# Reordered start-up of a cross-attention kernel: earlier context-weight loads and context products, one PSUM bank for the context scale/shift rows, and selectable engines for normalising and scaling

A Trainium2 kernel in Tile, reviewed for correctness before it was run.

## The reference

~~~python
import numpy as np
import jax
import jax.numpy as jnp
def _softmax(x, axis=-1):
    return jax.nn.softmax(x, axis=axis)
def _gelu(x):
    return jax.nn.gelu(x, approximate=True)
def _silu(x):
    return jax.nn.silu(x)
def _sigmoid(x):
    return jax.nn.sigmoid(x)
def _layernorm(x, axis=-1, eps=1e-05):
    m = jnp.mean(x, axis=axis, keepdims=True)
    v = jnp.var(x, axis=axis, keepdims=True)
    return (x - m) / jnp.sqrt(v + eps)
def _scatter_add(tgt, idx, src, axis=0):
    return tgt.at[idx].add(src)
def _segment_sum(src, seg, n):
    return jax.ops.segment_sum(src, seg, n)
kernel_name = 'mk_pixart_seq_d1_seqx_r2_67aa4b'
def setup_inputs(seed: int=0):
    np.random.seed(seed)
    _w = jnp.asarray
    def _rec_inputs():
        import jax
        import jax.numpy as jnp
        _rk = jax.random.key(seed)
        x = -0.0003929 + 0.9999 * jax.random.normal(jax.random.fold_in(_rk, 1), (16, 1024, 512), jnp.float32)
        _lenS = 1024 - jax.random.randint(jax.random.fold_in(_rk, 7), (16,), 0, max(1, 1024 // 4) + 1, jnp.int32)
        _lenS2 = 64 - jax.random.randint(jax.random.fold_in(_rk, 8), (16,), 0, max(1, 64 // 4) + 1, jnp.int32)
        _ctx_1024P = jax.random.normal(jax.random.fold_in(_rk, 11), (16, 16, 512), jnp.float32)
        _ctx_1024c = jax.random.dirichlet(jax.random.fold_in(_rk, 511), 0.3 * jnp.ones((16,), jnp.float32), (16, 64))
        _ctx_1024t = jnp.einsum('bsk,bkd->bsd', _ctx_1024c, _ctx_1024P)
        _ctx_1024t = _ctx_1024t * jax.lax.rsqrt(jnp.mean(jnp.square(_ctx_1024t)) + 1e-12) * 0.953939
        ctx_1024 = -1.39393e-06 + 0.999914 * (_ctx_1024t + 0.3 * jax.random.normal(jax.random.fold_in(_rk, 611), (16, 64, 512), jnp.float32))
        cond_1024 = -0.00920427 + 1.00102 * jax.random.normal(jax.random.fold_in(_rk, 12), (16, 512), jnp.float32)
        return (x, ctx_1024, cond_1024)
    x, ctx_1024, cond_1024 = _rec_inputs()
    def _L0_xcond_setup():
        import jax, jax.numpy as jnp
        import numpy as np
        EPS = 1e-05
        def _ada_ln(x, c, W_ss, b_ss):
            mu = jnp.mean(x, axis=-1, keepdims=True)
            var = jnp.mean((x - mu) ** 2, axis=-1, keepdims=True)
            h = (x - mu) / jnp.sqrt(var + EPS)
            ss = jax.nn.silu(c) @ W_ss + b_ss
            scale, bias = jnp.split(ss, 2, axis=-1)
            return (1.0 + scale)[:, None, :] * h + bias[:, None, :]
        key = jax.random.key(seed)
        ks = jax.random.split(key, 12)
        B, Lq, Lkv, H = (8, 1024, 256, 512)
        s = 0.02
        return {'x_q': jax.random.normal(ks[0], (B, Lq, H), jnp.float32), 'x_kv': jax.random.normal(ks[1], (B, Lkv, H), jnp.float32), 't_vec': jax.random.normal(ks[2], (B, H), jnp.float32), 'Wq': jax.random.normal(ks[3], (H, H), jnp.float32) * s, 'bq': jnp.zeros((H,), jnp.float32), 'Wkv': jax.random.normal(ks[4], (H, 2 * H), jnp.float32) * s, 'bkv': jnp.zeros((2 * H,), jnp.float32), 'Wp': jax.random.normal(ks[5], (H, H), jnp.float32) * s, 'bp': jnp.zeros((H,), jnp.float32), 'Wss_q': jax.random.normal(ks[6], (H, 2 * H), jnp.float32) * s, 'bss_q': jnp.zeros((2 * H,), jnp.float32), 'Wss_kv': jax.random.normal(ks[7], (H, 2 * H), jnp.float32) * s, 'bss_kv': jnp.zeros((2 * H,), jnp.float32)}
    _L0_xcond_all = _L0_xcond_setup()
    _L0_xcond_in = {k: v for k, v in _L0_xcond_all.items() if k in ('Wq', 'bq', 'Wkv', 'bkv', 'Wp', 'bp', 'Wss_q', 'bss_q', 'Wss_kv', 'bss_kv')}
    del _L0_xcond_all
    return {'x': x, 'ctx_1024': ctx_1024, 'cond_1024': cond_1024, 'L0_xcond_Wq': _L0_xcond_in['Wq'], 'L0_xcond_bq': _L0_xcond_in['bq'], 'L0_xcond_Wkv': _L0_xcond_in['Wkv'], 'L0_xcond_bkv': _L0_xcond_in['bkv'], 'L0_xcond_Wp': _L0_xcond_in['Wp'], 'L0_xcond_bp': _L0_xcond_in['bp'], 'L0_xcond_Wss_q': _L0_xcond_in['Wss_q'], 'L0_xcond_bss_q': _L0_xcond_in['bss_q'], 'L0_xcond_Wss_kv': _L0_xcond_in['Wss_kv'], 'L0_xcond_bss_kv': _L0_xcond_in['bss_kv']}
def reference(x, ctx_1024, cond_1024, L0_xcond_Wq, L0_xcond_bq, L0_xcond_Wkv, L0_xcond_bkv, L0_xcond_Wp, L0_xcond_bp, L0_xcond_Wss_q, L0_xcond_bss_q, L0_xcond_Wss_kv, L0_xcond_bss_kv):
    import jax
    import jax.numpy as jnp
    def _L0_xcond_ref(x_q, x_kv, t_vec, Wq, bq, Wkv, bkv, Wp, bp, Wss_q, bss_q, Wss_kv, bss_kv):
        import jax, jax.numpy as jnp
        import numpy as np
        EPS = 1e-05
        def _ada_ln(x, c, W_ss, b_ss):
            mu = jnp.mean(x, axis=-1, keepdims=True)
            var = jnp.mean((x - mu) ** 2, axis=-1, keepdims=True)
            h = (x - mu) / jnp.sqrt(var + EPS)
            ss = jax.nn.silu(c) @ W_ss + b_ss
            scale, bias = jnp.split(ss, 2, axis=-1)
            return (1.0 + scale)[:, None, :] * h + bias[:, None, :]
        B, Lq, H = x_q.shape
        Lkv = x_kv.shape[1]
        nh = 16
        dh = H // nh
        xq = _ada_ln(x_q, t_vec, Wss_q, bss_q)
        xkv = _ada_ln(x_kv, t_vec, Wss_kv, bss_kv)
        q = (xq @ Wq + bq).reshape(B, Lq, nh, dh)
        kv = (xkv @ Wkv + bkv).reshape(B, Lkv, 2, nh, dh)
        k = kv[:, :, 0]
        v = kv[:, :, 1]
        scores = jnp.einsum('bqhd,bkhd->bhqk', q, k) / jnp.sqrt(jnp.float32(dh))
        attn = jax.nn.softmax(scores, axis=-1)
        out = jnp.einsum('bhqk,bkhd->bqhd', attn, v).reshape(B, Lq, H)
        return x_q + (out @ Wp + bp)
    x = _L0_xcond_ref(x, ctx_1024, cond_1024, L0_xcond_Wq, L0_xcond_bq, L0_xcond_Wkv, L0_xcond_bkv, L0_xcond_Wp, L0_xcond_bp, L0_xcond_Wss_q, L0_xcond_bss_q, L0_xcond_Wss_kv, L0_xcond_bss_kv)
    return x
_drawn_inputs = setup_inputs
def setup_inputs(seed=0):
    import zlib
    import numpy as np
    out = dict(_drawn_inputs(seed))
    spreads = {'L0_xcond_bq': (0.0, 2.0),
     'L0_xcond_bkv': (0.0, 0.1),
     'L0_xcond_bp': (0.0, 0.1),
     'L0_xcond_bss_q': (0.0, 0.8),
     'L0_xcond_bss_kv': (0.0, 0.341)}
    factors = {'L0_xcond_Wq': 6.191, 'L0_xcond_Wss_q': 8.0}
    for name, (base, spread) in spreads.items():
        noise = np.random.default_rng([zlib.crc32(name.encode()), seed]).standard_normal(out[name].shape)
        drawn = base * np.exp(spread * noise) if base else spread * noise
        out[name] = jnp.asarray(drawn.astype(out[name].dtype))
    for name, factor in factors.items():
        out[name] = (out[name] * factor).astype(out[name].dtype)
    return out
~~~

## The kernel before

This version passed the check below.

Parts that the change does not touch are left out, as marked.

~~~python
import math
from contextlib import ExitStack
import concourse.bass as bass
import concourse.tile as tile
from concourse import mybir
from concourse._compat import with_exitstack
from concourse.masks import make_identity
F32 = mybir.dt.float32
AF = mybir.ActivationFunctionType
ALU = mybir.AluOpType
AX = mybir.AxisListType
PSUM = bass.MemoryType.PSUM
P = 128
EPS = 1e-5
@with_exitstack
def cross_attention_block(
    ctx: ExitStack,
    tc: tile.TileContext,
    x: bass.AP,
    context: bass.AP,
    cond: bass.AP,
    w_q: bass.AP,
# ... lines 23 to 28 left out
    b_ss_q: bass.AP,
    w_ss_kv: bass.AP,
    b_ss_kv: bass.AP,
    out: bass.AP,
):
    nc = tc.nc
    B, LQ, H = x.shape
    LKV = context.shape[1]
    NH = 16
    DH = H // NH
    NC = H // P
    HPC = P // DH
    TB = 512
    NT = TB // P
    BPB = LQ // TB
    NB = B * BPB
    NJ = TB // 32
    HK = LKV // 2
    SCALE = 1.0 / math.sqrt(DH)
    assert H == 512 and 2 * LKV == P and BPB == 2 and NC == 4 and HPC == 4 and B == 16
    const = ctx.enter_context(tc.tile_pool(name="const", bufs=1))
    xpool = ctx.enter_context(tc.tile_pool(name="xpool", bufs=2))
    hpool = ctx.enter_context(tc.tile_pool(name="hpool", bufs=1))
    qpool = ctx.enter_context(tc.tile_pool(name="qpool", bufs=2))
    big = ctx.enter_context(tc.tile_pool(name="big", bufs=1))
    rpool = ctx.enter_context(tc.tile_pool(name="rpool", bufs=1))
    opool = ctx.enter_context(tc.tile_pool(name="opool", bufs=1))
    kvpool = ctx.enter_context(tc.tile_pool(name="kvpool", bufs=1))
    wpool = ctx.enter_context(tc.tile_pool(name="wpool", bufs=1))
    dram = ctx.enter_context(tc.tile_pool(name="dram", bufs=2, space=bass.MemoryType.DRAM))
    small = ctx.enter_context(tc.tile_pool(name="small", bufs=3))
    ps_s = ctx.enter_context(tc.tile_pool(name="ps_s", bufs=2, space=PSUM))
    ps_m = ctx.enter_context(tc.tile_pool(name="ps_m", bufs=1, space=PSUM))
# ... lines 62 to 64 left out
    def bank(name, k=None):
        if k is None:
            k = ring.pop(0)
            ring.append(k)
        return ps_m.tile([P, TB], F32, tag=f"mm{k}", name=name)
    early = opool.tile([P, NC, TB], F32, tag="ot", name="early").rearrange("p c n -> p (c n)")
# ... lines 71 to 80 left out
    GROUPS = {"A": 0, "B": 1}
    PER = B // len(GROUPS)
    def load_x(i, ts=None):
        t = x_tiles[i] if ts and ts[0] else xpool.tile([P, NT, H], F32, tag="x", name=f"x_{i}")
# ... lines 85 to 88 left out
        else:
            src = rows_of(x, i)
        if ts is None:
            nc.sync.dma_start(t, src)
        else:
            for k in ts:
                nc.sync.dma_start(t[:, k, :], src[:, k, :])
        x_tiles[i] = t
    def load_residual(i):
        tag = "r" if i < NB - 1 else "x"
        r = xpool.tile([P, NT, H], F32, tag=tag, name=f"r_{i}")
# ... lines 100 to 102 left out
    SS_HOMES = {
        ("kv", 0): (big, "big0"),
        ("kv", 1): (big, "big1"),
        ("q", 0): (rpool, "spread"),
        ("q", 1): (qpool, "wq"),
    }
    def load_scale_shift(name, w, j, h):
        if h == 0:
            pool, tag = SS_HOMES[name, j]
            w_ss[name, j] = pool.tile([P, NC, H], F32, tag=tag, name=f"wss_{name}_{j}")
# ... lines 113 to 117 left out
    NBR = 6 * NC
# ... lines 119 to 124 left out
    w_k_sb = big.tile([P, NC, H], F32, tag="big3", name="w_k_sb")
    wv_sums = xpool.tile([P, 4, NC // 2, H // 2], F32, tag="r", name="wv_sums")
    w_v_sb = xpool.tile([P, NC, H], F32, tag="r", name="w_v_sb")
    def load_context_weights(j, m, k):
        t = (w_k_sb, w_v_sb)[j]
        half = H // 2
        at = j * H + m * half
# ... lines 132 to 135 left out
    w_q_sb = const.tile([P, NC, H], F32, name="w_q_sb")
    def load_query_weights():
        nc.sync.dma_start(w_q_sb, w_q.rearrange("(c p) o -> p c o", p=P))
    b_v_sb = opool.tile([P, H], F32, tag="s1", name="b_v_sb")
# ... lines 140 to 142 left out
    b_p_sb = const.tile([P, H], F32, name="b_p_sb")
    w_p_sb = const.tile([P, NC, H], F32, name="w_p_sb")
# ... lines 145 to 148 left out
    ident = const.tile([P, P], F32, name="ident")
    make_identity(nc, ident)
    load_biases()
    eps_sb = const.tile([P, 1], F32, name="eps_sb")
    nc.vector.memset(eps_sb, EPS)
    ln_half = const.tile([P, 1], F32, name="ln_half")
    nc.vector.memset(ln_half, -math.log(2.0))
    BW = 32
    WARM = 36
    silu_t = early_tile(P, NC * BW).rearrange("p (c b) -> p c b", c=NC)
    nc.vector.memset(silu_t, 0.0)
    pc = bank("pc", 0)
    for c in range(NC):
        nc.tensor.transpose(
# ... lines 163 to 165 left out
    den = early_tile(P, NC * B).rearrange("p (c b) -> p c b", c=NC)
    nc.scalar.activation(den, pcv, AF.Exp, scale=-1.0)
    nc.vector.tensor_scalar_add(den, den, 1.0)
    nc.vector.reciprocal(den, den)
    nc.vector.tensor_tensor(silu_t[:, :, :B], pcv, den, ALU.mult)
    bias_t = const.tile([P, NBR], F32, name="bias_t")
    bq_t = bias_t[:, 4 * NC : 5 * NC]
    bk_t = bias_t[:, 5 * NC : 6 * NC]
    def biases():
        pb = bank("pb", 1)
        nc.tensor.transpose(pb[:, :NBR], brow, ident[:NBR, :NBR])
        nc.vector.tensor_copy(bias_t, pb[:, :NBR])
        ones = bias_t[:, : 4 * NC].rearrange("p (n h c) -> p n h c", n=2, h=2)[:, :, 0, :]
        nc.vector.tensor_scalar_add(ones, ones, 1.0)
    ss, pss_tiles = {}, {}
    spares = {}
    def spare(name, half):
        if half == 0:
            spares[name] = ps_s.tile([P, 2, TB], F32, tag="s", name=name)
        return spares[name][:, half, :]
    def scale_shift_rows(name, h, e):
        if h == 0 and e == 0:
            pss_tiles[name] = [bank(f"ps{k}_kv", 2 + k) if name == "kv" else spare("ss_q", k) for k in range(2)]
        pss = pss_tiles[name][0]
        for c in range(NC):
            for p in (2 * e, 2 * e + 1):
                nc.tensor.matmul(
                    pss[32 * p : 32 * p + 32, h * P : (h + 1) * P],
                    lhsT=silu_t[:, c, :],
                    rhs=w_ss[name, h][:, c, p * P : (p + 1) * P],
                    start=(c == 0),
                    stop=(c == NC - 1),
                    skip_group_check=True,
                )
    ssr = {}
    def scale_shift_taken(name, h, n=1):
        ssr[name, h] = early_tile(P, n * P)
        nc.vector.tensor_copy(ssr[name, h], pss_tiles[name][0][:, h * P : (h + n) * P])
    def scale_shift(name, off, h, n=1):
        rows = ssr.pop((name, h))
        pst = pss_tiles[name][1]
        if h == 0:
            ss[name] = const.tile([P, 2 * NC, BW], F32, name=f"ss_{name}")
# ... lines 209 to 213 left out
        for j in range(h, h + n):
            both_ = ss[name].rearrange("p (e j c) b -> p e j c b", e=2, j=2)[:, :, j]
            bias = bias_t[:, off : off + 2 * NC].rearrange("p (e j c) -> p e j c", e=2, j=2)
            nc.vector.tensor_tensor(
                both_,
                pst[:, j * P : (j + 1) * P].rearrange("p (e c b) -> p e c b", e=2, c=2),
                bias[:, :, j].unsqueeze(3).to_broadcast([P, 2, 2, BW]),
                ALU.add,
            )
    def row_stats(mv, r):
        bs = small.tile([P, 6], F32, tag="bs", name="bs")
        nc.vector.bn_stats(bs, r)
        nc.vector.bn_aggr(mv, bs)
    def rstd_of(mv, n, apart):
        rstd = small.tile([P, 2, n], F32, tag="rstdq", name="rstdq")
        work = small.tile([P, 4, n], F32, tag="workq", name="workq")
        half, w, ve, minus = (work[:, k, :] for k in range(4))
        mean, var = mv[:, :, 0], mv[:, :, 1]
        nc.scalar.activation(half, var, AF.Ln, bias=eps_sb)
        nc.scalar.activation(half, half, AF.Exp, scale=-0.5, bias=ln_half)
        if apart:
            nc.scalar.activation(w, half, AF.Square, scale=2.0)
            nc.scalar.activation(ve, var, AF.Identity, bias=eps_sb)
            nc.scalar.mul(minus, mean, -1.0)
            nc.gpsimd.tensor_tensor(w, ve, w, ALU.mult)
            nc.gpsimd.tensor_scalar(w, w, -1.0, 3.0, ALU.mult, ALU.add)
            nc.gpsimd.tensor_tensor(rstd[:, 0, :], w, half, ALU.mult)
            nc.gpsimd.tensor_tensor(rstd[:, 1, :], rstd[:, 0, :], minus, ALU.mult)
        else:
            tt = nc.vector.scalar_tensor_tensor
            tt(w, half, -4.0, half, ALU.mult, ALU.mult)
            tt(w, var, EPS, w, ALU.add, ALU.mult)
            tt(rstd[:, 0, :], w, 3.0, half, ALU.add, ALU.mult)
            tt(rstd[:, 1, :], rstd[:, 0, :], -1.0, mean, ALU.mult, ALU.mult)
        return rstd
    q_mv, q_rstd = {}, {}
    def q_stats(i, ts=range(NT)):
        if ts[0] == 0:
            q_mv[i] = small.tile([P, NT, 2], F32, tag="mvq", name=f"mvq_{i}")
        for t in ts:
            row_stats(q_mv[i][:, t, :], x_tiles[i][:, t, :])
    def q_scale(i, h=None):
        if h is None:
            q_rstd[i] = rstd_of(q_mv.pop(i), NT, True)
        else:
            q_rstd[i, h] = rstd_of(q_mv[i][:, 2 * h : 2 * h + 2], 2, False)
    def normalise(dst, src, rstd, j):
        nc.scalar.activation(
            dst, src, AF.Identity, bias=rstd[:, 1, j : j + 1], scale=rstd[:, 0, j : j + 1]
        )
    def hidden(i, ts):
        for t in ts:
            row = x_tiles[i][:, t, :]
            if i != "A":
                normalise(row, row, q_rstd[i], t)
                continue
            rstd, j = q_rstd[i, t // 2], t % 2
            if j == 0:
                nc.vector.tensor_scalar(
                    row, row, rstd[:, 0, j : j + 1], rstd[:, 1, j : j + 1], ALU.mult, ALU.add
                )
            else:
                normalise(row, row, rstd, j)
    def residual(i, ts=range(NT)):
        for t in ts:
            nc.gpsimd.tensor_add(r_tiles[i][:, t, :], r_tiles[i][:, t, :], b_p_sb)
    k_tiles, v_tiles = {}, {}
    xt_tiles, qt_tiles, ht_tiles = {}, {}, {}
    def turn(i, ts):
        if ts[0] == 0:
            ht_tiles[i] = hpool.tile([P, 4, NC, NT, 32], F32, tag="ht", name=f"ht_{i}")
        for t in ts:
            nc.vector.transpose(
                ht_tiles[i][:, :, :, t, :].rearrange("p k c b -> p c k b"),
                x_tiles[i][:, t, :].rearrange("p (c k b) -> p c k b", c=NC, k=4),
            )
        if ts[-1] == NT - 1:
            x_tiles.pop(i)
    def features_tile(i):
        if i in GROUPS:
            pool, tag = (big, "big0") if i == "A" else (qpool, "vb")
            t = pool.tile([P, NC, TB], F32, tag=tag, name=f"xk_{i}", bufs=1)
        else:
            t = qpool.tile([P, 4, NC, NT * 32], F32, tag="xt", name=f"xt_{i}")
        xt_tiles[i] = t
        return t
    def move(i, two=False, ks=range(4)):
        if ks[0] == 0:
            features_tile(i)
        ht, xt = ht_tiles[i], xt_tiles[i]
        if ks[-1] == 3:
            ht_tiles.pop(i)
        for k in ks:
            for g in range(4):
                (nc.gpsimd if two and g % 2 else nc.sync).dma_start(
                    xt[32 * k : 32 * k + 32, g],
                    ht[32 * g : 32 * g + 32, k].rearrange("p c t b -> p c (t b)"),
                )
    def turned_features(i, t):
        if t == 0:
            features_tile(i)
        if t < 2:
            spares[i, t] = ps_s.tile([P, 2, TB], F32, tag="s", name=f"pxk_{i}_{t}")
# ... lines 317 to 323 left out
    turned = {}
    def modulated(i, k, n, eng):
        t = 2 * n if eng is nc.vector else 2 * n + 1
        for c in (2 * k, 2 * k + 1):
            for j in range(2):
# ... lines 329 to 331 left out
                dst = xt_tiles[i][:, c, t * P + j * LKV : t * P + (j + 1) * LKV]
                scale = ss["kv"][:, c, b : b + 1]
                shift = ss["kv"][:, NC + c, b : b + 1]
                if eng is nc.vector:
                    eng.tensor_scalar(dst, src, scale, shift, ALU.mult, ALU.add)
                else:
                    eng.activation(dst, src, AF.Identity, scale=scale, bias=shift)
    pxt = []
    def turned_products():
        features_tile(0)
        pxt.extend(spare(f"pxt_{c // 2}", c % 2) for c in range(NC))
        for t in range(NT):
            for c in range(NC):
                nc.tensor.transpose(
                    pxt[c][:, t * P : (t + 1) * P], x_tiles[0][:, t, c * P : (c + 1) * P], ident
                )
        x_tiles.pop(0)
    def turned_scaled(c):
        nc.scalar.activation(
            xt_tiles[0][:, :, c].rearrange("p g (t b) -> p t g b", t=NT),
            pxt[c].rearrange("p (t g b) -> p t g b", t=NT, g=4),
            AF.Identity,
            scale=ss["q"][:, c, 0:1],
            bias=ss["q"][:, NC + c, 0:1],
        )
    def scale_features(i, cs=range(NC)):
        xt, b = xt_tiles[i], i // BPB
        for c in cs:
            nc.scalar.activation(
                xt[:, :, c, :],
                xt[:, :, c, :],
                AF.Identity,
                scale=ss["q"][:, c, b : b + 1],
                bias=ss["q"][:, NC + c, b : b + 1],
            )
    HO, HT, HC = H // 2, TB // 2, NC // 2
    wsums, xsums = {}, {}
    def column_half(w, m, k):
        return w[:, k * HC : (k + 1) * HC, m * HO : (m + 1) * HO]
    def column_sums(name, w, tile_, steps=range(4), eng=nc.gpsimd):
        t = wsums[name] = tile_
        for k in steps:
            a, b, op = (
                (column_half(w, 1, 0), column_half(w, 1, 1), ALU.add),
                (t[:, 0], column_half(w, 0, 0), ALU.subtract),
                (column_half(w, 0, 0), column_half(w, 1, 0), ALU.subtract),
                (column_half(w, 0, 1), t[:, 1], ALU.subtract),
            )[k]
            eng.tensor_tensor(t[:, k], a, b, op)
    def feature_half(i, k, n):
        if i in GROUPS:
            return xt_tiles[i][:, k * HC : (k + 1) * HC, n * HT : (n + 1) * HT]
        return xt_tiles[i][:, 2 * n : 2 * n + 2, k * HC : (k + 1) * HC, :]
    def feature_sums(i, eng=nc.gpsimd, steps=range(4)):
        if i in GROUPS:
            if i not in xsums:
                pool, tag = (big, "big1") if i == "A" else (opool, "ot")
                xsums[i] = pool.tile([P, 4, HC, HT], F32, tag=tag, name=f"xk_sums_{i}")
        else:
            if "q" not in xsums:
                xsums["q"] = qpool.tile([P, 4, 2, HC, P], F32, tag="wq", name="xt_sums")
# ... lines 393 to 395 left out
        for k in steps:
# ... lines 397 to 401 left out
            )[k]
            eng.tensor_tensor(dst, a, b, ALU.subtract)
    CONTEXT_BANKS = {
        ("A", "k"): (0, 1),
# ... lines 406 to 410 left out
    def operands(i, name, n):
        w, ws, t = {"q": w_q_sb, "k": w_k_sb, "v": w_v_sb}[name], wsums.get(name), xsums.get(i)
        return {
            1: lambda: (column_half(w, 0, 0), feature_half(i, 0, 0)),
# ... lines 415 to 421 left out
    def seven(i, name, n, banks):
# ... lines 423 to 425 left out
        if new:
            qa[name, k] = bank(f"p{name}_{i}_{n}", banks[k])
        acc_ = qa[name, k]
        for m in range(2):
# ... lines 430 to 446 left out
    def seed(i, name, banks):
        qa[name, 1] = bank(f"p{name}_{i}_2", banks[1])
        nc.scalar.copy(qa[name, 1], qa[name, 0])
    OUTS = {1: (0, 0, 0), 2: (1, 0, 0), 6: (0, 1, 0), 7: (1, 1, 1), 3: (0, 0, 1)}
    ADDS = {2: (1, 0, 0), 5: (0, 1, 1), 4: (1, 1, 0)}
# ... lines 452 to 462 left out
    def query_out(i, n):
        k, m, h = OUTS[n]
        if n == 2:
            qt_tiles[i] = qpool.tile([P, NC, TB], F32, tag="qt", name=f"qt_{i}", bufs=1)
        for o in (2 * m, 2 * m + 1):
            src, dst = places(qt_tiles[i], "q", h, k, o)
            nc.scalar.activation(dst, src, AF.Identity, bias=bq_t[:, o : o + 1])
    def query_added(i, n):
        k, m, h = ADDS[n]
        for o in (2, 3):
            src, dst = places(qt_tiles[i], "q", h, k, o)
            nc.vector.tensor_tensor(dst, src, dst, ALU.add)
    K_all = {g: kvpool.tile([P, NC, TB], F32, tag=f"K{g}", name=f"K_{g}") for g in GROUPS}
    V_all = {g: kvpool.tile([P, PER, 2, P], F32, tag=f"V{g}", name=f"V_{g}") for g in GROUPS}
# ... lines 477 to 480 left out
    def key_out(i, n):
        k, m, h = OUTS[n]
        for o in (2 * m, 2 * m + 1):
            src = qa["k", k][:, o % 2 * HT : (o % 2 + 1) * HT]
            dst = K_all[i][:, o, h * HT : (h + 1) * HT]
            nc.scalar.activation(dst, src, AF.Identity, bias=bk_t[:, o : o + 1])
    def key_added(i, n):
        k, m, h = ADDS[n]
        src = qa["k", k].rearrange("p (o n) -> p o n", o=2)
        dst = K_all[i][:, 2 * m : 2 * m + 2, h * HT : (h + 1) * HT]
        nc.vector.tensor_tensor(dst, src, dst, ALU.add)
    stages = {}
    def value_places(i, m, h, k):
        if i not in stages:
            stages[i] = wpool.tile([P, NT, H], F32, tag="WT", name=f"stage_{i}")
        dst = stages[i][:, 2 * h : 2 * h + 2, m * HO : (m + 1) * HO]
        return qa["v", k].rearrange("p (t f) -> p t f", t=2), dst
    def value_out(i, n):
        k, m, h = OUTS[n]
        src, dst = value_places(i, m, h, k)
        b = b_v_sb[:, m * HO : (m + 1) * HO]
        nc.vector.tensor_tensor(dst, src, b.unsqueeze(1).to_broadcast([P, 2, HO]), ALU.add)
    def value_added(i, n):
        k, m, h = ADDS[n]
        src, dst = value_places(i, m, h, k)
        nc.vector.tensor_tensor(dst, src, dst, ALU.add)
    def value_move(i, cs):
        alone = PER - 1 if i == "B" else None
        for c in cs:
            m = c // 2
            cols = slice(c * P, (c + 1) * P)
            for j in range(2):
                ts = list(range(NT))
                if alone is not None and alone % 2 == j:
                    ts.remove(alone // 2)
                nc.sync.dma_start(
                    V_all[i][64 * m : 64 * m + 64, 2 * ts[0] + j : 2 * ts[-1] + j + 1 : 2, c % 2, :],
                    stages[i][j * LKV : (j + 1) * LKV, ts[0] : ts[-1] + 1, cols],
                )
            for z in range(2 if alone is not None else 0):
                at = alone % 2 * LKV + z * HK
                nc.sync.dma_start(
                    V_all[i][32 * c : 32 * c + 32, alone, z, :],
                    stages[i][at : at + HK, alone // 2, cols],
                )
    def context_product(i, name, n):
        seven(i, name, n, CONTEXT_BANKS[i, name])
    def context_out(i, name, n):
        if i != "A" and n == 1:
            seed(i, name, CONTEXT_BANKS[i, name])
# ... lines 531 to 538 left out
    def score_products(i, z):
        kt, qt = k_tiles[i // BPB], qt_tiles[i]
        pss = [ps_s.tile([P, 2, TB], F32, tag="s", name=f"ps_{i}_{z}_{e}") for e in range(2)]
# ... lines 542 to 551 left out
        if z == 0:
            m_tiles[i] = small.tile([P, 2, HPC, NJ], F32, tag="m2", name=f"m2_{i}")
        if i < NB - 1:
            pool, tag = big, f"big{i % 2 * 2 if z == 0 else 1}"
        else:
            pool, tag = ((hpool, "ht"), (qpool, "xt"))[z]
        s_tiles[i, z] = pool.tile([P, HPC, TB], F32, tag=tag, name=f"s_{i}_{z}")
        s_banks[i, z] = pss
# ... lines 560 to 577 left out
    def spread(i, src, name, other=False):
        if other:
            t = qpool.tile([P, 4, NC, NT * 32], F32, tag="xt", name=name)
            t = t.rearrange("p g c n -> p (g c n)")
        else:
            t = rpool.tile([P, HPC * TB], F32, tag="spread", name=name)
# ... lines 584 to 586 left out
    def maxima(i):
        m = small.tile([P, HPC * NJ], F32, tag="m", name=f"m_{i}")
        both(m, m_tiles.pop(i), ALU.max)
        mb_tiles[i] = spread(i, m, f"mb_{i}", other=i == NB - 1)
    def subtract(i, eng=nc.gpsimd, zs=(0, 1)):
        for z in zs:
            eng.tensor_tensor(s_tiles[i, z], s_tiles[i, z], mb_tiles[i], ALU.subtract)
    l_tiles = {}
    raw_tiles = {}
    def weights(i, z):
        s = p = s_tiles[i, z]
        if z == 1 and paired(i):
            raw_tiles[i] = s
            p = s_tiles[i, z] = big.tile([P, HPC, TB], F32, tag="big3", name=f"p_{i}")
# ... lines 601 to 612 left out
    def sums(i, z):
        if z == 0:
            l_tiles[i] = small.tile([P, 2, HPC, NJ], F32, tag="l2", name=f"l2_{i}", bufs=1)
# ... lines 616 to 623 left out
    def inverse(i):
        v = small.tile([P, HPC * NJ], F32, tag="v", name=f"v_{i}")
        both(v, l_tiles.pop(i), ALU.add)
        nc.vector.reciprocal(v, v)
        vb_tiles[i] = spread(i, v, f"vb_{i}", other=i == NB - 1)
    def divide(i, eng=nc.gpsimd):
        vb = vb_tiles.pop(i)
        for z in range(2):
            eng.tensor_tensor(s_tiles[i, z], s_tiles[i, z], vb, ALU.mult)
    sum_tiles, lt_tiles, vt_rows = {}, {}, {}
    def total(i):
        if 0 < i < NB - 2:
            t = qpool.tile([P, HPC, TB], F32, tag="vb", name=f"sum_{i}", bufs=1)
        else:
            pool, tag = (xpool, "x") if i else (big, "big2")
            t = pool.tile([P, HPC, TB], F32, tag=tag, name=f"sum_{i}")
        nc.gpsimd.tensor_tensor(t, s_tiles[i, 0], s_tiles[i, 1], ALU.add)
        sum_tiles[i] = t
    def row_total(i):
        lt_tiles[i] = small.tile([P, HPC, NJ], F32, tag="lt", name=f"lt_{i}")
        nc.vector.tensor_reduce(
            lt_tiles[i],
            sum_tiles.pop(i).rearrange("p r (j a) -> p r j a", a=32),
            AX.X,
            ALU.add,
            apply_transpose=True,
        )
    def halves_total(i):
        lt_tiles[i] = small.tile([P, HPC, NJ], F32, tag="lt", name=f"lt_{i}")
        both(lt_tiles[i].rearrange("p r j -> p (r j)"), l_tiles.pop(i), ALU.add)
    def inverse_rows(i):
        lt = lt_tiles.pop(i)
        nc.vector.reciprocal(lt, lt)
        v = small.tile([P, NC, NJ], F32, tag="vr", name=f"vr_{i}")
        d = dram.tile([NC, 32, HPC, NJ], F32, tag="lt", name=f"ltd_{i}")
# ... lines 659 to 662 left out
    def spread_rows(i):
        v = vt_rows.pop(i).rearrange("p c j -> p (c j)")
        t = qpool.tile([P, NC, TB], F32, tag="vb", name=f"vb_{i}", bufs=1)
# ... lines 666 to 669 left out
    def divided(i):
        vb = vb_tiles.pop(i)
        pool, tag = (big, "big2") if i == NB - 2 else (opool, "ot")
        ot = pool.tile([P, NC, TB], F32, tag=tag, name=f"ot_{i}")
        ot_tiles[i] = ot
        po = po_tiles.pop(i)
        for e in range(len(po)):
            if len(po) == NC:
                nc.vector.tensor_tensor(ot[:, e, :], po[e], vb[:, e, :], ALU.mult)
            else:
                cs = slice(2 * e, 2 * e + 2)
                nc.vector.tensor_tensor(ot[:, cs, :], po[e], vb[:, cs, :], ALU.mult)
    po_tiles, ot_tiles = {}, {}
    def mix(i, apart=True, ks=(None,) * NC):
        vt = v_tiles[i // BPB]
        if apart:
            pairs = [ps_s.tile([P, 2, TB], F32, tag="s", name=f"po_{i}_{e}") for e in range(2)]
            po = [pairs[c // 2][:, c % 2, :] for c in range(NC)]
            po_tiles[i] = pairs
        else:
            po = [bank(f"po_{i}_{c}", ks[c]) for c in range(NC)]
            po_tiles[i] = po
        for z in range(2):
            p = s_tiles.pop((i, z))
            if paired(i):
                for r in range(HPC):
                    for g in range(2):
# ... lines 697 to 703 left out
                        )
                continue
            for r in range(HPC):
                for c in range(NC):
# ... lines 708 to 715 left out
    def mixed(i, es=(0, 1)):
        if es[0] == 0:
            if i == NB - 2:
                ot = hpool.tile([P, 4, NC, NT, 32], F32, tag="ht", name=f"ot_{i}")
                ot_tiles[i] = ot.rearrange("p k c t b -> p k (c t b)")
            else:
                ot_tiles[i] = opool.tile([P, NC, TB], F32, tag="ot", name=f"ot_{i}")
# ... lines 723 to 728 left out
    def project(i, t, later=False):
        pp = bank(f"pp_{i}_{t}")
        for c in range(NC):
            nc.tensor.matmul(
# ... lines 733 to 750 left out
    def weight_sums():
        tt = nc.gpsimd.tensor_tensor
        WT = wt[0] = wpool.tile([P, 4, HC, HO], F32, tag="WT", name="WT")
        tt(WT[:, 0], half_weights(0, 1), half_weights(1, 1), ALU.add)
        tt(WT[:, 1], WT[:, 0], half_weights(0, 0), ALU.subtract)
        tt(WT[:, 2], half_weights(0, 0), half_weights(0, 1), ALU.subtract)
        tt(WT[:, 3], half_weights(1, 0), WT[:, 1], ALU.subtract)
    b_first, b_second = b_p_sb[:, :HO], b_p_sb[:, HO:]
    b_diff = const.tile([P, HO], F32, name="b_diff")
# ... lines 760 to 764 left out
    def biased(i, k):
        b = b_first if k == 2 else b_diff
        k = acc_bank(i, 1 if k == 2 else 7)
        acc[k] = bank(f"pp_{i}_{k}", k)
        b = b.unsqueeze(1).to_broadcast([P, 2, HO])
        nc.scalar.copy(acc[k].rearrange("p (t h) -> p t h", t=2), b)
# ... lines 771 to 773 left out
    def row_sums(i, n):
        tt = nc.gpsimd.tensor_tensor
        if n == 0:
            s1_tiles[i] = opool.tile([P, HC, HT], F32, tag="s1", name=f"s1_{i}")
            tt(s1_tiles[i], half_rows(i, 1, 0), half_rows(i, 0, 0), ALU.subtract)
            tt(half_rows(i, 1, 0), half_rows(i, 1, 1), half_rows(i, 1, 0), ALU.subtract)
        else:
            s2_tiles[i] = opool.tile([P, HC, HT], F32, tag="s2", name=f"s2_{i}")
            tt(s2_tiles[i], half_rows(i, 1, 1), s1_tiles[i], ALU.subtract)
            tt(half_rows(i, 0, 1), half_rows(i, 0, 1), s2_tiles[i], ALU.subtract)
    def product(i, n):
# ... lines 785 to 795 left out
        if n == 2:
            acc[k] = bank(f"pp_{i}_{n}", k)
        for t in range(2):
            for c in range(HC):
# ... lines 800 to 807 left out
    def added(i, n):
# ... lines 809 to 812 left out
        if i == NB - 1:
            for ts in ((0,), (1,)) if n == 3 else ((0, 1),):
                ts = slice(ts[0], ts[-1] + 1)
                nc.vector.tensor_add(r[:, ts, :], a[:, ts, :], r[:, ts, :])
                if n in (2, 3, 4, 5):
                    dst = rows_of(out, i)[:, 2 * m : 2 * m + 2, o * HO : (o + 1) * HO]
                    nc.sync.dma_start(dst[:, ts, :], r[:, ts, :])
            return
        nc.vector.tensor_add(r, a, r)
        if n in (3, 4):
            nc.sync.dma_start(
                rows_of(out, i)[:, 2 * m : 2 * m + 2, :], r_tiles[i][:, 2 * m : 2 * m + 2, :]
            )
    w_k_sums = big.tile([P, 4, HC, HO], F32, tag="big2", name="w_k_sums")
    warm = bank("warm", 1)
    for _ in range(WARM):
        nc.tensor.transpose(warm[:, :P], ident, ident)
    load_x("A", (0,))
    load_x("A", (1,))
    load_scale_shift("kv", w_ss_kv, 0, 0)
    load_scale_shift("kv", w_ss_kv, 0, 1)
    load_context_weights(0, 0, 0)
    load_x("A", (2,))
    load_x("A", (3,))
    load_scale_shift("kv", w_ss_kv, 1, 0)
    load_scale_shift("kv", w_ss_kv, 1, 1)
    q_stats("A", (0,))
    q_stats("A", (1,))
    q_stats("A", (2,))
    q_stats("A", (3,))
    biases()
    scale_shift_rows("kv", 0, 0)
    scale_shift_rows("kv", 0, 1)
    q_scale("A", 0)
    q_scale("A", 1)
    hidden("A", (3,))
    hidden("A", (0,))
    hidden("A", (1,))
    turned_features("A", 0)
    load_context_weights(0, 1, 0)
    load_context_weights(0, 1, 1)
    turned_features("A", 1)
    load_context_weights(0, 0, 1)
    scale_shift_taken("kv", 0)
    hidden("A", (2,))
    turned_features("A", 2)
    turned_features("A", 3)
    column_sums("k", w_k_sb, w_k_sums, (0,))
    load_context_weights(1, 0, 0)
    load_context_weights(1, 0, 1)
    scale_shift("kv", 2 * NC, 0)
    load_x(0)
    scale_shift_rows("kv", 1, 0)
    scale_shift_rows("kv", 1, 1)
    column_sums("k", w_k_sb, w_k_sums, (2,))
    modulated("A", 0, 0, nc.scalar)
    modulated("A", 0, 0, nc.vector)
    scale_shift_taken("kv", 1)
    scale_shift("kv", 2 * NC, 1)
    modulated("A", 1, 1, nc.scalar)
    modulated("A", 1, 0, nc.vector)
    context_product("A", "k", 1)
    load_scale_shift("q", w_ss_q, 0, 0)
    load_scale_shift("q", w_ss_q, 0, 1)
    context_product("A", "v", 1)
    column_sums("k", w_k_sb, w_k_sums, (1,))
    modulated("A", 1, 0, nc.scalar)
    context_product("A", "k", 2)
    modulated("A", 0, 1, nc.vector)
    modulated("A", 1, 1, nc.vector)
    modulated("A", 0, 1, nc.scalar)
    context_out("A", "k", 1)
    feature_sums("A", nc.vector, (0,))
    context_product("A", "v", 2)
    feature_sums("A", nc.vector, (1,))
    context_out("A", "k", 2)
    q_stats(0, (0,))
    load_scale_shift("q", w_ss_q, 1, 0)
    load_scale_shift("q", w_ss_q, 1, 1)
    feature_sums("A", nc.vector, (2,))
    load_context_weights(1, 1, 0)
    load_context_weights(1, 1, 1)
    load_value_bias()
    q_stats(0, (1,))
    context_product("A", "k", 7)
    context_out("A", "k", 7)
    load_x("B")
    q_stats(0, (2,))
    q_stats(0, (3,))
    context_product("A", "k", 6)
    q_scale(0)
    scale_shift_rows("q", 0, 0)
    scale_shift_rows("q", 0, 1)
    column_sums("v", w_v_sb, wv_sums, (0,))
    column_sums("v", w_v_sb, wv_sums, (1,))
    hidden(0, (2,))
    hidden(0, (0,))
    scale_shift_rows("q", 1, 0)
    scale_shift_rows("q", 1, 1)
    feature_sums("A", nc.vector, (3,))
    scale_shift_taken("q", 0, 2)
    w_q_sums = qpool.tile([P, 4, HC, HO], F32, tag="wq", name="w_q_sums")
    context_product("A", "k", 4)
    load_query_weights()
    scale_shift("q", 0, 0, 2)
    hidden(0, (3,))
    hidden(0, (1,))
    load_x(1)
    turned_products()
    context_out("A", "v", 1)
    context_out("A", "k", 6)
    context_out("A", "v", 2)
    context_product("A", "k", 5)
    q_stats("B", (0,))
    q_stats("B", (1,))
    turned_scaled(1)
    column_sums("v", w_v_sb, wv_sums, (2,))
    turned_scaled(2)
    turned_scaled(3)
    column_sums("v", w_v_sb, wv_sums, (3,))
    q_stats("B", (2,))
    context_product("A", "v", 6)
    column_sums("k", w_k_sb, w_k_sums, (3,))
    q_stats("B", (3,))
    turned_scaled(0)
    context_product("A", "v", 7)
    context_out("A", "k", 4)
    feature_sums(0, nc.gpsimd, (0,))
    context_out("A", "k", 5)
    context_product("A", "k", 3)
    q_scale("B")
    hidden("B", (0,))
    context_out("A", "v", 7)
    hidden("B", (1,))
    feature_sums(0, nc.gpsimd, (1,))
    context_out("A", "v", 6)
    hidden("B", (3,))
    turned_features("B", 0)
    modulated("B", 0, 0, nc.vector)
    q_stats(1, (0,))
    column_sums("q", w_q_sb, w_q_sums, (2,))
    turned_features("B", 1)
    context_out("A", "k", 3)
    column_sums("q", w_q_sb, w_q_sums, (0,))
    q_stats(1, (1,))
    hidden("B", (2,))
    context_product("A", "v", 5)
    q_stats(1, (2,))
    feature_sums(0, nc.gpsimd, (2,))
    turned_features("B", 2)
    q_stats(1, (3,))
    modulated("B", 0, 0, nc.scalar)
    context_out("A", "v", 5)
    modulated("B", 1, 0, nc.scalar)
    load_projection()
    query_product(0, 1)
    load_projection_bias()
    turned_features("B", 3)
    q_scale(1)
    query_seed(0)
    hidden(1, (0,))
    hidden(1, (1,))
    hidden(1, (2,))
    hidden(1, (3,))
    modulated("B", 1, 1, nc.vector)
    context_product("A", "v", 4)
    column_sums("q", w_q_sb, w_q_sums, (1,))
    context_product("A", "v", 3)
    modulated("B", 0, 1, nc.scalar)
    modulated("B", 0, 1, nc.vector)
    turn(1, (0,))
    turn(1, (1,))
    turn(1, (2,))
    column_sums("q", w_q_sb, w_q_sums, (3,))
    feature_sums(0, nc.gpsimd, (3,))
    query_product(0, 2)
    turn(1, (3,))
    query_out(0, 2)
    context_out("A", "v", 3)
    load_x(2)
    q_stats(2, (0,))
    q_stats(2, (1,))
    move(1, two=True, ks=(0,))
    q_stats(2, (2,))
    modulated("B", 1, 1, nc.scalar)
    move(1, two=True, ks=(1,))
    move(1, two=True, ks=(2,))
    feature_sums("B", nc.gpsimd, (0,))
    query_product(0, 6)
    context_product("B", "k", 1)
    move(1, two=True, ks=(3,))
    query_out(0, 6)
    q_stats(2, (3,))
    q_scale(2)
    query_product(0, 7)
    query_out(0, 7)
    context_out("A", "v", 4)
    context_out("B", "k", 1)
    query_product(0, 5)
    load_x(3)
# ... lines 1013 to 1015 left out
    hidden(2, (1,))
    scale_features(1, (3,))
    query_added(0, 5)
    query_product(0, 3)
    hidden(2, (3,))
    modulated("B", 1, 0, nc.vector)
    turn(2, (0,))
    query_added(0, 4)
    feature_sums("B", nc.gpsimd, (1,))
    query_out(0, 3)
    scale_features(1, (2,))
    feature_sums("B", nc.gpsimd, (2,))
    context_product("B", "k", 6)
    scale_features(1, (0,))
    load_x(4)
    turn(2, (1,))
    turn(2, (2,))
    turn(2, (3,))
    scale_features(1, (1,))
    move(2, ks=(0,))
    move(2, ks=(1,))
# ... lines 1037 to 1044 left out
    q_stats(3, (2,))
    context_out("B", "k", 6)
    query_product(1, 1)
    feature_sums(1, nc.gpsimd, (0,))
    feature_sums(1, nc.gpsimd, (1,))
    feature_sums("B", nc.gpsimd, (3,))
    context_product("B", "k", 2)
    query_seed(1)
    feature_sums(1, nc.gpsimd, (2,))
    context_out("B", "k", 2)
    q_stats(3, (3,))
    q_scale(3)
    score_products(0, 1)
    move(2, ks=(3,))
    query_product(1, 2)
    context_product("B", "k", 7)
    hidden(3, (1,))
    query_product(1, 6)
    context_product("B", "k", 5)
    maximum(0, 1, 0)
    feature_sums(1, nc.gpsimd, (3,))
    maximum(0, 1, 1)
    maxima(0)
# ... lines 1068 to 1082 left out
    turn(3, (1,))
    context_out("B", "k", 7)
    subtract(0, zs=(1,))
    query_out(1, 7)
    value_move("A", (0,))
    query_product(1, 5)
    query_added(1, 5)
    context_product("B", "k", 4)
    context_out("B", "k", 5)
    scale_features(2, (0,))
    scale_features(2, (1,))
    turn(3, (2,))
    weights(0, 0)
    query_product(1, 3)
    context_product("B", "k", 3)
    query_product(1, 4)
    load_x(5)
# ... lines 1100 to 1102 left out
    q_stats(4, (2,))
    context_out("B", "k", 3)
    context_out("B", "k", 4)
    query_added(1, 4)
    move(3, ks=(1,))
    query_out(1, 3)
    scale_features(2, (3,))
    move(3, ks=(2,))
    q_stats(4, (3,))
    context_product("B", "v", 1)
    total(0)
    scale_features(2, (2,))
    score_products(1, 0)
    context_out("B", "v", 1)
    feature_sums(2, nc.gpsimd, (0,))
    query_product(2, 1)
    row_total(0)
    context_product("B", "v", 2)
    swapped(0)
    q_scale(4)
    feature_sums(2, nc.gpsimd, (1,))
    feature_sums(2, nc.gpsimd, (2,))
    maximum(1, 0, 0)
    hidden(4, (0,))
# ... lines 1127 to 1492 left out
_INS = [
# ... lines 1494 to 1507 left out
_OUTS = [((16, 1024, 512), "float32")]
def kernel(**inputs):
# ... lines 1510 to 1516 left out
    for name in _INS:
        a = _np.ascontiguousarray(inputs[name])
        arrays[f"in_{name}_dram"] = a
        args.append(nc.dram_tensor(f"in_{name}_dram", a.shape, _mybir.dt.from_np(a.dtype), kind="ExternalInput").ap())
    for i, (shape, dtype) in enumerate(_OUTS):
        dt = _mybir.dt.from_np(_np.dtype(dtype))
        args.append(nc.dram_tensor(f"out_{i}_dram", shape, dt, kind="ExternalOutput").ap())
# ... lines 1524 to 1528 left out
~~~

## The change

The change shortens the start of the kernel, so that the first context group reaches its key and value products sooner. All context-weight loads are issued near the front. The first two row tiles go through statistics, normalisation, transposition and modulation before the other two, and value product 1 starts earlier. The context scale/shift rows and their transposes now share bank 3, which leaves bank 2 free for that product. `hidden` and `scale_features` take an engine argument so that work can be placed on VectorE or ScalarE explicitly.

~~~diff
--- before.py
+++ after.py
@@ -184,9 +184,13 @@
             spares[name] = ps_s.tile([P, 2, TB], F32, tag="s", name=name)
         return spares[name][:, half, :]
     def scale_shift_rows(name, h, e):
         if h == 0 and e == 0:
-            pss_tiles[name] = [bank(f"ps{k}_kv", 2 + k) if name == "kv" else spare("ss_q", k) for k in range(2)]
+            if name == "kv":
+                both_rows = bank("ps_kv", 3)
+                pss_tiles[name] = [both_rows[:, k * 2 * P : (k + 1) * 2 * P] for k in range(2)]
+            else:
+                pss_tiles[name] = [spare("ss_q", k) for k in range(2)]
         pss = pss_tiles[name][0]
         for c in range(NC):
             for p in (2 * e, 2 * e + 1):
                 nc.tensor.matmul(
@@ -260,21 +264,18 @@
     def normalise(dst, src, rstd, j):
         nc.scalar.activation(
             dst, src, AF.Identity, bias=rstd[:, 1, j : j + 1], scale=rstd[:, 0, j : j + 1]
         )
-    def hidden(i, ts):
+    def hidden(i, ts, eng=None):
         for t in ts:
             row = x_tiles[i][:, t, :]
-            if i != "A":
-                normalise(row, row, q_rstd[i], t)
-                continue
-            rstd, j = q_rstd[i, t // 2], t % 2
-            if j == 0:
-                nc.vector.tensor_scalar(
+            rstd, j = (q_rstd[i, t // 2], t % 2) if i == "A" else (q_rstd[i], t)
+            if eng in (None, nc.scalar):
+                normalise(row, row, rstd, j)
+            else:
+                eng.tensor_scalar(
                     row, row, rstd[:, 0, j : j + 1], rstd[:, 1, j : j + 1], ALU.mult, ALU.add
                 )
-            else:
-                normalise(row, row, rstd, j)
     def residual(i, ts=range(NT)):
         for t in ts:
             nc.gpsimd.tensor_add(r_tiles[i][:, t, :], r_tiles[i][:, t, :], b_p_sb)
     k_tiles, v_tiles = {}, {}
@@ -353,18 +354,16 @@
             AF.Identity,
             scale=ss["q"][:, c, 0:1],
             bias=ss["q"][:, NC + c, 0:1],
         )
-    def scale_features(i, cs=range(NC)):
+    def scale_features(i, cs=range(NC), eng=None):
         xt, b = xt_tiles[i], i // BPB
         for c in cs:
-            nc.scalar.activation(
-                xt[:, :, c, :],
-                xt[:, :, c, :],
-                AF.Identity,
-                scale=ss["q"][:, c, b : b + 1],
-                bias=ss["q"][:, NC + c, b : b + 1],
-            )
+            t, scale, shift = xt[:, :, c, :], ss["q"][:, c, b : b + 1], ss["q"][:, NC + c, b : b + 1]
+            if eng in (None, nc.scalar):
+                nc.scalar.activation(t, t, AF.Identity, scale=scale, bias=shift)
+            else:
+                eng.tensor_scalar(t, t, scale, shift, ALU.mult, ALU.add)
     HO, HT, HC = H // 2, TB // 2, NC // 2
     wsums, xsums = {}, {}
     def column_half(w, m, k):
         return w[:, k * HC : (k + 1) * HC, m * HO : (m + 1) * HO]
@@ -831,68 +830,69 @@
     load_x("A", (1,))
     load_scale_shift("kv", w_ss_kv, 0, 0)
     load_scale_shift("kv", w_ss_kv, 0, 1)
     load_context_weights(0, 0, 0)
+    load_context_weights(1, 0, 0)
+    load_scale_shift("kv", w_ss_kv, 1, 0)
+    load_scale_shift("kv", w_ss_kv, 1, 1)
     load_x("A", (2,))
     load_x("A", (3,))
-    load_scale_shift("kv", w_ss_kv, 1, 0)
-    load_scale_shift("kv", w_ss_kv, 1, 1)
+    load_context_weights(0, 0, 1)
+    load_context_weights(0, 1, 0)
+    load_context_weights(1, 0, 1)
+    load_context_weights(0, 1, 1)
+    load_context_weights(1, 1, 0)
+    load_context_weights(1, 1, 1)
     q_stats("A", (0,))
     q_stats("A", (1,))
+    q_scale("A", 0)
+    scale_shift_rows("kv", 0, 0)
+    biases()
+    hidden("A", (0,), nc.vector)
+    hidden("A", (1,))
+    scale_shift_rows("kv", 0, 1)
+    scale_shift_taken("kv", 0)
+    turned_features("A", 0)
+    scale_shift("kv", 2 * NC, 0)
+    turned_features("A", 1)
+    modulated("A", 0, 0, nc.scalar)
+    modulated("A", 0, 0, nc.vector)
+    context_product("A", "k", 1)
     q_stats("A", (2,))
     q_stats("A", (3,))
-    biases()
-    scale_shift_rows("kv", 0, 0)
-    scale_shift_rows("kv", 0, 1)
-    q_scale("A", 0)
     q_scale("A", 1)
+    scale_shift_rows("kv", 1, 0)
+    scale_shift_rows("kv", 1, 1)
+    scale_shift_taken("kv", 1)
+    context_product("A", "v", 1)
+    scale_shift("kv", 2 * NC, 1)
     hidden("A", (3,))
-    hidden("A", (0,))
-    hidden("A", (1,))
-    turned_features("A", 0)
-    load_context_weights(0, 1, 0)
-    load_context_weights(0, 1, 1)
-    turned_features("A", 1)
-    load_context_weights(0, 0, 1)
-    scale_shift_taken("kv", 0)
-    hidden("A", (2,))
+    modulated("A", 1, 0, nc.vector)
+    modulated("A", 1, 0, nc.scalar)
+    hidden("A", (2,), nc.vector)
     turned_features("A", 2)
     turned_features("A", 3)
+    context_product("A", "k", 2)
+    context_product("A", "v", 2)
+    column_sums("k", w_k_sb, w_k_sums, (2,))
+    modulated("A", 0, 1, nc.scalar)
+    modulated("A", 0, 1, nc.vector)
+    feature_sums("A", nc.vector, (0,))
+    context_out("A", "k", 1)
+    context_out("A", "v", 1)
+    context_out("A", "k", 2)
     column_sums("k", w_k_sb, w_k_sums, (0,))
-    load_context_weights(1, 0, 0)
-    load_context_weights(1, 0, 1)
-    scale_shift("kv", 2 * NC, 0)
     load_x(0)
-    scale_shift_rows("kv", 1, 0)
-    scale_shift_rows("kv", 1, 1)
-    column_sums("k", w_k_sb, w_k_sums, (2,))
-    modulated("A", 0, 0, nc.scalar)
-    modulated("A", 0, 0, nc.vector)
-    scale_shift_taken("kv", 1)
-    scale_shift("kv", 2 * NC, 1)
     modulated("A", 1, 1, nc.scalar)
-    modulated("A", 1, 0, nc.vector)
-    context_product("A", "k", 1)
     load_scale_shift("q", w_ss_q, 0, 0)
     load_scale_shift("q", w_ss_q, 0, 1)
-    context_product("A", "v", 1)
     column_sums("k", w_k_sb, w_k_sums, (1,))
-    modulated("A", 1, 0, nc.scalar)
-    context_product("A", "k", 2)
-    modulated("A", 0, 1, nc.vector)
     modulated("A", 1, 1, nc.vector)
-    modulated("A", 0, 1, nc.scalar)
-    context_out("A", "k", 1)
-    feature_sums("A", nc.vector, (0,))
-    context_product("A", "v", 2)
     feature_sums("A", nc.vector, (1,))
-    context_out("A", "k", 2)
     q_stats(0, (0,))
     load_scale_shift("q", w_ss_q, 1, 0)
     load_scale_shift("q", w_ss_q, 1, 1)
     feature_sums("A", nc.vector, (2,))
-    load_context_weights(1, 1, 0)
-    load_context_weights(1, 1, 1)
     load_value_bias()
     q_stats(0, (1,))
     context_product("A", "k", 7)
     context_out("A", "k", 7)
@@ -918,9 +918,8 @@
     hidden(0, (3,))
     hidden(0, (1,))
     load_x(1)
     turned_products()
-    context_out("A", "v", 1)
     context_out("A", "k", 6)
     context_out("A", "v", 2)
     context_product("A", "k", 5)
     q_stats("B", (0,))
~~~

## The check

The check is the build for the chip, then a run in the instruction-level simulator with its race detector on. The run must end, and the outputs must be finite and agree with the reference within bounds. The ways it can end:

A. it passes
B. a data race: two accesses to the same memory (SBUF, PSUM or DRAM) that nothing orders, a PSUM bank conflict among them
C. a semaphore race: a wait that different increments can meet, or an increment or clear that is not ordered with a wait and can change what the wait sees
D. deadlock or hang: instructions wait on each other for ever, whether the build finds the cycle, the simulator stops, or the run times out
E. NaN or inf turns up in an output or on the way
F. wrong values: finite, but they differ from the reference by more than the check allows
G. a read of memory that was never written or still holds another tile's data, or an access out of bounds
H. the build refuses the kernel: no space, an operand or instruction that the hardware rules do not allow, or a check of the builder such as low-precision accumulation
I. the chip stops the program with an error

## The review, before the run

Tile derives its dependencies from program order, so every moved call must still follow its producers in the text.

**Shared bank 3.** `both_rows` is split into columns 0:256 for rows and 256:512 for transposes.
- The `h` row slices end at column 256, and the `pst` slices end at 256 within their own half, so both are in bounds.
- The order is rows h=0, copy, transposes h=0, add, rows h=1, copy, transposes h=1. No accumulation group is open when a transpose starts.
- A start flag clears written-bits over a whole bank × quadrant but leaves data alone (the Trainium skill, "PSUM — Partial Sum Buffer"). The finished h=0 rows have also been copied out already.
- All of this is one tile, so bank-level tracking keeps program order. Safe.

**Other banks.** `pc` then product 1 use bank 0, and `warm`, `pb` then k product 2 use bank 1. The bank table is partly hidden; freeing bank 2 suggests the value products use 2 and 3. Value product 2 comes after `scale_shift("kv", 2 * NC, 1)`, so bank 3 is drained in order.

**SBUF slots.**
- `xk_A` takes `big0` after the last h=0 rows matmul.
- `xk_sums_A` takes `big1` after the last h=1 rows matmul.
- `w_v_sb` is still written before `wv_sums`.

**Weights.** All eight `load_context_weights` triples are present. (0,0,0) and (1,0,0) precede products 1. (0,0,1) and (1,0,1) precede products 2.

**Modulation.** All eight calls for "A" remain. k=0 needs only the h=0 scale/shift, and k=1 comes after h=1. Products 1 need (0,0) and products 2 need (1,0); both are written by then.

**Feature sums.** Step 0 now precedes `modulated("A", 1, 1, ...)`. Its operands are hidden. The Winograd pattern of `column_sums` and `row_sums` makes it B01 − B00, which uses k=0 only. Steps 1 and 2 still follow (1,1).

**Engine arguments.** `hidden("A", (0,), nc.vector)` follows `q_scale("A", 0)`. Rows 2 and 3 follow `q_scale("A", 1)`. The two engine forms are algebraically the same.

**Value output: the place of least trust.** `context_out("A", "v", 1)` has moved from after `turned_products()` to just before `context_out("A", "k", 2)`, ahead of `load_x(0)`.
- For group "A" there is no seeding, so product 1 goes through `OUTS[1] = (0, 0, 0)` into `value_out`, and product 2 is added through `ADDS[2]`.
- `value_out` takes `b = b_v_sb[:, m * HO : (m + 1) * HO]`, here columns 0:256, and adds it on VectorE.
- The apparent writer of `b_v_sb` is `load_value_bias()`. That call stayed where it was, after `feature_sums("A", nc.vector, (2,))`, and so now comes later than the read.
- In the old order the load came well before the read.

At the read, `b_v_sb` has no earlier writer, so no read-after-write edge exists. The later DMA only becomes ordered behind the read.

The tile is the first shown user of tag `s1` in `opool`. Its bytes are therefore unwritten and NaN-filled, and the tile has no slot yet, since a slot comes with the first write.

If the read ran, a 128 × 2 × 256 block of the value stage would be NaN. It would reach `V_A` through `value_move` and then the attention outputs. `value_added("A", 2)` cannot repair it. No scheduling freedom rescues this, because the recorded order is the reversed one. The left-out body of `load_value_bias` could only help if another, earlier write existed, and none is visible.

The direct description is a read of a tile never written. It could instead be reported as NaN in the data, as a builder refusal, or as a slot cycle.

A 5%, B 2%, C 1%, D 6%, E 16%, F 3%, G 59%, H 7%, I 1%.

Forecast: G

## The result

The version read memory that it had not written, or went out of bounds.

~~~text
RuntimeError: Attempt to read data for sbuf tensor xk_A_230 (id: 32) accessed memory that's potentially conflicting with
  - wss_kv_0_175 (line 112, id: 25)
~~~

## The repair

A later version passed the same check. Against the failing version:

~~~diff
--- before.py
+++ after.py
@@ -836,18 +836,19 @@
     load_scale_shift("kv", w_ss_kv, 1, 1)
     load_x("A", (2,))
     load_x("A", (3,))
     load_context_weights(0, 0, 1)
     load_context_weights(0, 1, 0)
     load_context_weights(1, 0, 1)
     load_context_weights(0, 1, 1)
     load_context_weights(1, 1, 0)
     load_context_weights(1, 1, 1)
+    load_value_bias()
     q_stats("A", (0,))
     q_stats("A", (1,))
     q_scale("A", 0)
     scale_shift_rows("kv", 0, 0)
     biases()
     hidden("A", (0,), nc.vector)
     hidden("A", (1,))
     scale_shift_rows("kv", 0, 1)
     scale_shift_taken("kv", 0)
@@ -870,35 +871,34 @@
     modulated("A", 1, 0, nc.scalar)
     hidden("A", (2,), nc.vector)
     turned_features("A", 2)
     turned_features("A", 3)
     context_product("A", "k", 2)
     context_product("A", "v", 2)
     column_sums("k", w_k_sb, w_k_sums, (2,))
     modulated("A", 0, 1, nc.scalar)
     modulated("A", 0, 1, nc.vector)
+    modulated("A", 1, 1, nc.vector)
+    modulated("A", 1, 1, nc.scalar)
     feature_sums("A", nc.vector, (0,))
     context_out("A", "k", 1)
     context_out("A", "v", 1)
     context_out("A", "k", 2)
     column_sums("k", w_k_sb, w_k_sums, (0,))
     load_x(0)
-    modulated("A", 1, 1, nc.scalar)
     load_scale_shift("q", w_ss_q, 0, 0)
     load_scale_shift("q", w_ss_q, 0, 1)
     column_sums("k", w_k_sb, w_k_sums, (1,))
-    modulated("A", 1, 1, nc.vector)
     feature_sums("A", nc.vector, (1,))
     q_stats(0, (0,))
     load_scale_shift("q", w_ss_q, 1, 0)
     load_scale_shift("q", w_ss_q, 1, 1)
     feature_sums("A", nc.vector, (2,))
-    load_value_bias()
     q_stats(0, (1,))
     context_product("A", "k", 7)
     context_out("A", "k", 7)
     load_x("B")
     q_stats(0, (2,))
     q_stats(0, (3,))
     context_product("A", "k", 6)
     q_scale(0)
     scale_shift_rows("q", 0, 0)
~~~

## Which parts matter

Each of these was run through the same check:

- the repair without its part at lines 885 to 885 (from `modulated("A", 1, 1, nc.scalar)`) of the failing version: passed the check
- the repair without its part at lines 889 to 889 (from `modulated("A", 1, 1, nc.vector)`) of the failing version: passed the check
- the repair without its part at lines 895 to 895 (from `load_value_bias()`) of the failing version: passed the check
- only the part of the repair at lines 879 to 879 (from `feature_sums("A", nc.vector, (0,))`) of the failing version: read memory that it had not written, or went out of bounds ("RuntimeError: Attempt to read data for sbuf tensor b_v_sb_102 (id: 11) accessed memory that's uninitialized")
- only the part of the repair at lines 895 to 895 (from `load_value_bias()`) of the failing version: was refused by the build ("  line 1522, in kernel: with _tile.TileContext(nc) as tc:")
- the repair without its part at lines 845 to 845 (from `q_stats("A", (0,))`) of the failing version: was refused by the build ("  line 1522, in kernel: with _tile.TileContext(nc) as tc:")

## Why

The failing version has two reads placed ahead of their writes. The tool stopped at the first one.

**First fault: the message as printed.** `xk_A` lives in pool `big`, tag `big0` (`features_tile`). The same tag was used earlier by the kv scale/shift weights (`("kv", 0): (big, "big0")`), so `wss_kv_0` is the earlier tenant of those bytes.

`xk_A` is filled by eight `modulated("A", k, n, eng)` calls. Each call writes channel chunks 2k and 2k+1 in row tile t, where t is 2n for VectorE and 2n+1 otherwise. The two (1, 1) calls therefore write channel chunks 2 and 3: columns 256:384 on VectorE and 384:512 on ScalarE. Together these are exactly `feature_half("A", 1, 1)`.

In the old order all eight calls preceded `feature_sums("A", nc.vector, (0,))`. In the new order only six do. The ScalarE (1, 1) call comes after `load_x(0)`, and the VectorE one after `column_sums("k", w_k_sb, w_k_sums, (1,))`.

A read recorded before its write gets no read-after-write edge. Step 0 therefore reads a quarter of `xk_A` that still holds `wss_kv_0`, hence "potentially conflicting with - wss_kv_0_175".

The operand table of `feature_sums` is left out above, so the reader is found by elimination:
- Placing both (1, 1) calls just before step 0 removes this message.
- Between that point and their places in the failing version, step 0 is the only call shown to read `xk_A`. The `context_out` calls read PSUM, and `column_sums` reads weights.

**Second fault, hidden behind the first.** `context_out("A", "v", 1)` reads `b_v_sb` through `value_out`, but `load_value_bias()` follows it. With only the insertion at line 879, the run stops with "sbuf tensor b_v_sb_102 (id: 11) accessed memory that's uninitialized".

**The repair.**
- The two `modulated` lines inserted at 879 cure the first fault. They restore write before read.
- The `load_value_bias()` inserted at 845 cures the second in the same way. It is needed, because 879 alone still fails.
- The deletions at 885, 889 and 895 are tidying. The repair without each of them passed, so repeating a modulation or the bias load did no harm in this check.
- Deleting line 895 without adding 845 leaves no shown call that loads the bias, and the build refuses the kernel. Both runs of that kind show this.

**Not settled.**
- The printed line of those two refusals does not give the builder's reason.
- The insertion at 845 alone, and both insertions with no deletion at all, are not run.
- The operand table of step 0 is not shown; the runs point to (1, 1) as one operand and do not settle the other.

## On a chip

Yes, judging by the code: no dependency makes step 0 wait for the (1, 1) writes, so it would take leftover scale/shift weights as features and give wrong key and value products for group A. The bias read would likewise add whatever bytes lay in `b_v_sb`. No chip run is shown.

## The review in hindsight

The letter was right, and the fault named as least trusted is real: the run with only the insertion at 879 stops at `b_v_sb`. It is not the fault the tool reported first, and the review cleared that one.

The step that went wrong is: "The Winograd pattern of `column_sums` and `row_sums` makes it B01 − B00, which uses k=0 only." The step table of `feature_sums` is left out, so its order was inferred from two sibling functions and then used to close the suspicion. The exact operands could not be read from the lines shown.

Two visible facts argued for leaving it open:
- In the version that passed, every `modulated("A", ...)` call stood before step 0, and the change put step 0 ahead of both (1, 1) calls.
- The untouched schedule of group "B" runs step 0 after `modulated("B", 1, 1, nc.scalar)` but before `modulated("B", 1, 0, nc.vector)`. That fits a step needing (0, 1) and (1, 1) just as well as the guess.

The review saw the reorder ("Step 0 now precedes `modulated("A", 1, 1, ...)`") and had the right kind of failure in hand, yet gave the probability to another read.

## What to carry to other kernels

When a change reorders calls, list, for each reader that changed place relative to a writer, the exact region it reads and check that the writes whose data it needs stand earlier in the text. Tile builds its edges from that order and cannot repair a reversed pair. Where the operands of a step are not visible, treat the old order as a requirement and do not clear the move by analogy. Keep looking after the first such read, because one message can hide a second fault of the same kind.
